# A change to a kernel

A Trainium2 kernel in raw Bass. Each change is traced through the code before it is run; then its result is given, and at the end why.

## The inputs

From the reference program:

~~~python
kernel_name = 'mk_seq_postln_d1_jaxref_r8_f0c93c'
~~~

The reference program's inputs, by name, type and shape:

~~~text
L0_attn_x: float32 [8, 512, 256]
L0_attn_Wq: float32 [16, 256, 16]
L0_attn_bq: float32 [16, 16]
L0_attn_Wk: float32 [16, 256, 16]
L0_attn_bk: float32 [16, 16]
L0_attn_Wv: float32 [16, 256, 16]
L0_attn_bv: float32 [16, 16]
L0_attn_Wo: float32 [256, 256]
L0_attn_bo: float32 [256]
L0_ffn_gate_w: float32 [256, 768]
L0_ffn_up_w: float32 [256, 768]
L0_ffn_down_w: float32 [768, 256]
L0_ffn_gate_scale: float32 [768]
L0_ffn_up_scale: float32 [768]
L0_ffn_down_scale: float32 [256]
~~~

## The kernel

This version passes the check below. Parts that the changes do not touch are left out, as marked.

~~~python
import concourse.bass as bass
from concourse import mybir
from concourse.alu_op_type import AluOpType as ALU
from contextlib import ExitStack
F32 = mybir.dt.float32
F32R = mybir.dt.float32r
BF16 = mybir.dt.bfloat16
FP8 = mybir.dt.float8e4
ACT = mybir.ActivationFunctionType
AX = mybir.AxisListType
def layer(nc, x, xT_in, wq, bq, wk, bk, wv, bv, wo, bo, gate_w, up_w, down_w, gate_s, up_s, down_s, out):
    B, T, C = x.shape
    D = 16
    H = C // D
    HG = 4
    G = H // HG
    P = 128
    TB = T // P
    KC = C // P
    I = gate_w.shape[1]
    IC = I // P
    SCALE = float(D) ** -0.5
    EPS = 1e-5
    NP = 6
    RM, RP = 2, 2 + NP * D
    MG = 5
    RA = RP + -(-P // MG)
    R0 = RP // 32 * 32
    HW = 32
# ... lines 30 to 36 left out
    NU = 10
    NM = 6
    q_scratch = nc.dram_tensor("q_scratch", (2, NP, D, H // 2, T), BF16, kind="Internal").ap()
    k_scratch = nc.dram_tensor("k_scratch", (2, NP, D, H // 2, T), BF16, kind="Internal").ap()
    m_scratch = nc.dram_tensor("m_scratch", (G, TB, RM, HG, P), BF16, kind="Internal").ap()
    ctx = ExitStack()
    with ctx:
        def sb(name, shape, dt=F32):
            return ctx.enter_context(nc.sbuf_tensor(name, shape, dt))
        def sem(name):
            return ctx.enter_context(nc.semaphore(name))
# ... lines 48 to 50 left out
        w_q, w_k, w_v, w_o = (sb(n, [P, KC, C]) for n in ("w_q", "w_k", "w_v", "w_o"))
        b_q, b_k = sb("b_q", [P, KC]), sb("b_k", [P, KC])
        b_v, b_o, s_down = sb("b_v", [P, C]), sb("b_o", [P, C]), sb("s_down", [P, C])
# ... lines 54 to 57 left out
        stats = sb("stats", [P, TB, 6])
# ... lines 59 to 62 left out
        mask_q, mask_k = sb("mask_q", [P, P], BF16), sb("mask_k", [P, P], BF16)
# ... lines 64 to 69 left out
        warm, act_warm = sb("warm", [P, T], BF16), sb("act_warm", [P, TB])
# ... lines 71 to 75 left out
        def carve(cols, dt=F32):
            return place[0].enter_context(nc.sbuf_tensor(next(names), [P, cols], dt))[:, :]
        xT = carve(2 * KC * T).rearrange("p (z k t) -> p z k t", z=2, k=KC)
        part = carve(4 * 3 * T, BF16).rearrange("p (n a t) -> p n a t", n=4, a=3)
        rest = carve(2 * T).rearrange("p (z t) -> p z t", z=2)
        q_st = carve(H * T, BF16).rearrange("p (g h t) -> p g h t", g=G, h=HG)
        k_st = carve(H * T, BF16).rearrange("p (g h t) -> p g h t", g=G, h=HG)
        v_st = carve(2 * TB * H * HW).rearrange("p (z b h w) -> p z b h w", z=2, b=TB, h=H)
# ... lines 84 to 86 left out
        probs = carve(NU * T).rearrange("p (u t) -> p u t", u=NU)
# ... lines 88 to 93 left out
        y_sum = carve(TB * C).rearrange("p (b c) -> p b c", b=TB)
# ... lines 95 to 97 left out
        f_full = carve(3 * T).rearrange("p (z t) -> p z t", z=3)
        f_h, f_l = (carve(2 * IC * T, F32R).rearrange("p (z k t) -> p z k t", z=2, k=IC) for _ in range(2))
        ps = ctx.enter_context(nc.psum_tensor("ps", [P, 8, T], F32))
        MX, TM, YB, MB = 2, 5, 6, 7
        max_bf = ps[:, TM, :].bitcast(BF16)
        row_halves = [ps[0:RM, bank, :].bitcast(BF16) for bank in (0, YB)]
        GATE, UP, DOWN = (2, 3, 0), (4, 5, 1), 6
        HT = ((MB, UP[0]), (UP[1], GATE[1]))
        LAST = (2, 7)
        resid_v = resid[:, :].rearrange("p (n b c) -> p n b c", n=B, b=TB)
        means_v = means[:, :].rearrange("p (n b) -> p n b", n=B)
        rstd_v = rstd[:, :].rearrange("p (n b) -> p n b", n=B)
        q_in, k_in, bias_in = sem("q_in"), sem("k_in"), sem("bias_in")
        const_in, late_in, scales_in = sem("const_in"), sem("late_in"), sem("scales_in")
        warm_ready, act_warmed, zeros_loaded = sem("warm_ready"), sem("act_warmed"), sem("zeros_loaded")
        pool_const = sem("pool_const")
        mask_filled, mask_filled_late = sem("mask_filled"), sem("mask_filled_late")
        dve_const = sem("dve_const")
        xT_loaded = [sem("xT_loaded0"), sem("xT_loaded1")]
# ... lines 117 to 122 stand in the diff
        v_full, v_raw, v_out = sem("v_full"), sem("v_raw"), sem("v_out")
        stack_loaded = [sem(f"stack_loaded{g}") for g in range(G)]
        max_full, max_taken = sem("max_full"), sem("max_taken")
        mhi_ready, mpart_ready = sem("mhi_ready"), sem("mpart_ready")
        mT_full, mT_out = sem("mT_full"), sem("mT_out")
        rows_full, rows_out = sem("rows_full"), sem("rows_out")
# ... lines 129 to 135 left out
        ynT_full, ynT_out = sem("ynT_full"), sem("ynT_out")
        xb_ready = sem("xb_ready")
        o_full, o_out = sem("o_full"), sem("o_out")
        st1_ready, mom_ready = sem("st1_ready"), sem("mom_ready")
        mom_copied, veps_ready, rstd_ready = sem("mom_copied"), sem("veps_ready"), sem("rstd_ready")
        quant, w_loaded = sem("quant"), [sem(f"w_loaded{m}") for m in range(3)]
# ... lines 142 to 148 stand in the diff
        stored = sem("stored")
        def wait(eng, s, value):
            if value > 0:
                eng.wait_ge(s, value)
        ONES = 1.0019378662109375
        def fill_mask(eng, stack, rows, g):
            return eng.tensor_copy(stack[R0:RA, g:g + 2].rearrange("p g h (b t) -> p (g h b) t", b=TB),
                                   rows[R0:RA, :].unsqueeze(1).to_broadcast([RA - R0, 2 * HG * TB, P]))
        WIDTH = [T] * (B - 1) + [T // 2]
# ... lines 158 to 163 stand in the diff
            at = (h - heads[0]) * (T if i > 1 else P * (i + 1))
            return MX + 2 * (u % 2) + at // T, at % T
        def prob_cols(j, h):
# ... lines 167 to 175 stand in the diff
                eng.dma_start(stack[row:row + D * len(run), g], src).then_inc(stack_loaded[g], 16)
                row += D * len(run)
        def stack_count(n):
            return 96 + 48 * n
        def parts_count(n):
            return 32 + 48 * n
        def groups_done(n, t):
            return NU * (G * n + 2 * t + 2)
        def attention_over(eng):
            for s, count in [(st_full, NU * W), (max_full, NM * W), (pv_done, 2 * W), (mT_full, W),
                             (late_in, 16 * NLATE), (scales_in, 16 * NSCALE)]:
                eng.wait_ge(s, count)
            for k in range(4):
                eng.wait_ge(part_stored[k], parts_count(B - 1))
                eng.wait_ge(lo_ready[k], B)
                eng.wait_ge(mrow_stored[k], 16 * (B if k else B - 1))
        @block.sync
        def _(sp):
            def part_rows(n, k, a, b, step=1):
                return (q_scratch, k_scratch)[k % 2][k // 2, a:b:step].rearrange("a d h t -> (d h) a t")
            def first_parts(k):
                sp.wait_ge(mid_ready[k], 1)
                rows = part_rows(0, k, 0, 2) if k % 2 else part_rows(0, k, 0, 4, 3)
                sp.dma_start(rows, part[:, k, 0:2, :]).then_inc(part_stored[k], 16)
                sp.wait_ge(lo_ready[k], 1)
                rows = part_rows(0, k, 2, 3) if k % 2 else part_rows(0, k, 5, 6)
                sp.dma_start(rows, part[:, k, 2:3, :]).then_inc(part_stored[k], 16)
            def store_parts(n, k):
                for g in (2 * (k // 2), 2 * (k // 2) + 1):
                    sp.wait_ge(stack_loaded[g], stack_count(n - 1))
                sp.wait_ge(mid_ready[k], n + 1)
                if k % 2 == 0:
                    sp.dma_start(part_rows(n, k, 0, 3), part[:, k, 0:1, :].to_broadcast([P, 3, T])).then_inc(part_stored[k], 16)
                    sp.dma_start(part_rows(n, k, 3, 5), part[:, k, 1:2, :].to_broadcast([P, 2, T])).then_inc(part_stored[k], 16)
                    sp.wait_ge(lo_ready[k], n + 1)
                    sp.dma_start(part_rows(n, k, 5, 6), part[:, k, 2:3, :]).then_inc(part_stored[k], 16)
                else:
                    sp.dma_start(part_rows(n, k, 3, 5), part[:, k, 0:2, :]).then_inc(part_stored[k], 16)
                    sp.dma_start(part_rows(n, k, 5, 6), part[:, k, 0:1, :]).then_inc(part_stored[k], 16)
                    sp.wait_ge(lo_ready[k], n + 1)
                    sp.dma_start(part_rows(n, k, 0, 3), part[:, k, :, :]).then_inc(part_stored[k], 16)
            def load_stack(n, g):
                t, heads = g // 2, slice(HG * (g % 2), HG * (g % 2) + HG)
                sp.wait_ge(st_full, NU * (G * (n - 1) + g + 1))
                for stack, scratch, k in ((q_st, q_scratch, 2 * t), (k_st, k_scratch, 2 * t + 1)):
                    sp.wait_ge(part_stored[k], parts_count(n))
                    sp.dma_start(stack[RM:RP, g], scratch[t, :, :, heads, :].rearrange("a d h t -> (a d) h t")).then_inc(stack_loaded[g], 16)
                sp.dma_start(q_st[0:RM, g], zero_rows[:, :].unsqueeze(1).to_broadcast([RM, HG, T])).then_inc(stack_loaded[g], 16)
            def store_mrow(n, g):
                sp.wait_ge(mT_out, n * G + g + 1)
                sp.dma_start(m_scratch[g].rearrange("i a h p -> (i a h) p"), mrow[0:TB * RM * HG, :]).then_inc(mrow_stored[g], 16)
            def load_mrow(n, g):
                sp.wait_ge(mrow_stored[g], (n + 1 if g else n) * 16)
                sp.dma_start(q_st[0:RM, g].rearrange("a h (i p) -> a h i p", i=TB),
                             m_scratch[g].rearrange("i a h p -> a h i p")).then_inc(mrow_loaded[g], 16)
            def load_xT(n):
                wait(sp, v_full, 2 * (n - 1))
                wait(sp, qk_full, 4 * (n - 1))
                sp.dma_start(xT[:, n % 2], xT_in[n]).then_inc(xT_loaded[n % 2], 16)
            def load_x(n):
                sp.dma_start(resid_v[:, n], x[n].rearrange("(b p) c -> p b c", p=P)).then_inc(x_loaded[n % 2], 16)
            def load_raw(m):
                w, q = ((gate_w, KC), (up_w, KC), (down_w, IC))[m]
# ... lines 239 to 257 stand in the diff
            sp.wait_ge(part_stored[2], parts_count(0))
            load_first(sp, q_st, q_scratch, FIRST_Q, 2)
            load_first(sp, q_st, q_scratch, FIRST_Q, 3)
            for n in range(B):
                nxt = n + 1 < B
                if n:
                    load_stack(n, 3)
                store_mrow(n, 1)
                load_mrow(n, 1)
                if n == 0:
                    sp.dma_start(w_o[:], wo.rearrange("(k p) n -> p k n", p=P)).then_inc(late_in, 16)
                    sp.dma_start(b_o[:], bo.partition_broadcast(P)).then_inc(late_in, 16)
                if nxt:
# ... lines 271 to 279 stand in the diff
                    load_x(0)
                store_mrow(n, 3)
                load_mrow(n, 3)
                if nxt:
                    store_parts(n + 1, 2)
# ... lines 285 to 287 left out
                if nxt:
                    store_mrow(n + 1, 0)
                    load_stack(n + 1, 2)
# ... lines 291 to 294 left out
                if n == 1:
                    sp.dma_start(s_down[:], down_s.partition_broadcast(P)).then_inc(scales_in, 16)
                    for dst, src in ((s_gate, gate_s), (s_up, up_s)):
                        sp.dma_start(dst[:], src).then_inc(scales_in, 16)
# ... lines 299 to 307 left out
        def _(pool):
            pool.memset(mask_q[:], 0.0).then_inc(pool_const, 1)
            pool.memset(mask_k[:], 0.0).then_inc(pool_const, 1)
            pool.memset(ident_bf[:], 0.0).then_inc(pool_const, 1)
            pool.memset(ident[:], 0.0).then_inc(pool_const, 1)
            pool.memset(half[:], -0.5).then_inc(pool_const, 1)
            done = [5]
            def refill(tile, fill, compare, base, pattern, channel):
                pool.wait_ge(pool_const, done[0])
                pool.affine_select(out=tile, in_=tile, compare_op=compare, fill=fill, base=base,
                                   pattern=pattern, channel_multiplier=channel).then_inc(pool_const, 1)
                done[0] += 1
            for a in range(MG):
                refill(mask_q[:], 2.0 ** (-24 * a), ALU.not_equal, MG * RP - a, [[1, P]], -MG)
            for e in range(MG):
                refill(mask_k[:], -2.0 ** (24 * e - 4), ALU.not_equal, MG * RP - e, [[1, P]], -MG)
            refill(mask_k[:], -2.0 ** (24 * MG - 4), ALU.is_ge, MG - 1 - MG * RP, [[-1, P]], MG)
            refill(ident_bf[:], 1.0, ALU.not_equal, 0, [[-1, P]], 1)
# ... lines 326 to 331 stand in the diff
                    pool.wait_ge(late_in, 16 * NLATE)
                r = resid_v[:, n]
                pool.tensor_tensor(r, r, b_o[:].unsqueeze(1).to_broadcast([P, TB, C]), ALU.add).then_inc(xb_ready, 1)
            def lo_part(n, k):
                pool.wait_ge(mid_ready[k], n + 1)
                pool.tensor_tensor(part[:, k, 2, :], rest[:, k % 2, :], part[:, k, 1, :], ALU.subtract).then_inc(lo_ready[k], 1)
            def mask_units(w, first, last, blocks, pattern):
                pool.wait_ge(exp_done, NU * w + last + 1)
# ... lines 340 to 344 left out
            pool.wait_ge(const_in, 16 * NCONST)
            for n in range(2):
                for v in range(2):
                    pool.wait_ge(v_raw, 2 * n + v + 1)
                    y = v_st[:, n, 2 * v:2 * v + 2, :, 0:D]
                    pool.tensor_tensor(y, y, b_v[:].rearrange("p (h d) -> p h d", h=H).unsqueeze(1).to_broadcast([P, 2, H, D]),
                                       ALU.add).then_inc(v_out, 1)
# ... lines 352 to 367 left out
            def f_lo(n, j):
                ic, cols = chunk(n, j)
                pool.wait_ge(fhi_ready, n * IC + j + 1)
                pool.tensor_tensor(f_l[:, n % 2, ic, cols], f_full[:, j % 3, 0:WIDTH[n]], f_h[:, n % 2, ic, cols].bitcast(F32),
                                   ALU.subtract).then_inc(flo_ready, 1)
            def take_rstd2(n, tbs=slice(0, TB)):
                pool.wait_ge(veps2_ready, n + 1 + (1 if tbs.start else 0))
                pool.tensor_tensor(rstd2[:, tbs], veps2[:, tbs], half[:, tbs], ALU.pow).then_inc(rstd2_ready, 1)
            for ic in range(IC):
                f_lo(0, ic)
                if ic == 5:
                    take_rstd(B - 1)
            for n in range(B - 1):
                for ic in range(IC - 1):
# ... lines 382 to 388 stand in the diff
        @block.scalar
        def _(act):
            def hi_part(n, k, bank=MB):
                bias = (b_q if k % 2 == 0 else b_k)[:, k // 2:k // 2 + 1]
                if n:
                    act.wait_ge(part_stored[k], parts_count(n - 1))
                act.wait_ge(qk_full, n * 4 + k + 1)
                act.activation(part[:, k, 0, :], ps[:, bank, :], ACT.Identity, bias=bias).then_inc(hi_ready, 1)
            def mid_part(n, k, src=None):
                act.wait_ge(rest_ready, n * 4 + k + 1)
                act.activation(part[:, k, 1, :], rest[:, k % 2, :] if src is None else src, ACT.Copy).then_inc(mid_ready[k], 1)
            def first_v(n, v, bank):
                act.wait_ge(v_full, 2 * n + v + 1)
                act.activation(v_st[:, n, 2 * v:2 * v + 2, :, 0:D], ps[:, bank, :].rearrange("p (b h d) -> p b h d", b=2, h=H),
                               ACT.Copy).then_inc(v_raw, 1)
            def empty_mT(w):
# ... lines 405 to 407 left out
                act.activation(mrow[0:TB * RM * HG, :], max_bf[0:TB * RM * HG, 0:P], ACT.Copy).then_inc(mT_out, 1)
            def empty_ynT(n, c, bank=TM):
                act.wait_ge(ynT_full, n * 2 + c + 1)
                wait(act, o_full, n * 2)
                act.activation(ynT[:, c, :], ps[:, bank, :], ACT.Copy).then_inc(ynT_out, 1)
            def exps(w, u):
# ... lines 414 to 418 left out
                act.activation(probs[:, u, :], ps[:, u % 2, :], ACT.Exp, scale=SCALE).then_inc(exp_done, 1)
            def empty_y(w):
                act.wait_ge(pv_done, 2 * w + 2)
                wait(act, yt_full, w)
                act.activation(yT, ps[:, YB, :], ACT.Copy).then_inc(yT_out, 1)
            def h_hi(n, par, c, bank):
# ... lines 425 to 446 stand in the diff
            for v in range(2):
                first_v(1, v, v)
            act.wait_ge(mask_filled, 4)
            act.wait_ge(part_stored[3], parts_count(0))
            for g in (2, 3):
                load_first(act, k_st, k_scratch, FIRST_K, g)
            act.wait_ge(rows_full, 1)
            act.activation(q_st[0:RM, 0, 0:2, :].rearrange("a h t -> a (h t)"), row_halves[0], ACT.Copy).then_inc(mT_out, 1)
            for n in range(B):
                for g in range(G):
# ... lines 457 to 486 left out
                    if last_n and g == 2:
                        for k in range(4):
                            act.wait_ge(part_stored[k], parts_count(B - 1))
                            act.wait_ge(lo_ready[k], B)
                        for c in range(KC):
                            h_hi(0, 0, c, HT[0][c])
            def silu(n, j):
                ic, _ = chunk(n, j)
                act.wait_ge(gu_full, n * IC + j + 1)
                wait(act, f_ready, n * IC + j - 2)
                act.activation(sgate[:, j % 3, 0:WIDTH[n]], ps[:, GATE[j % 3], 0:WIDTH[n]], ACT.Silu,
                               scale=s_gate[:, ic:ic + 1]).then_inc(sg_ready, 1)
            def f_hi(n, j):
                ic, cols = chunk(n, j)
                act.wait_ge(f_ready, n * IC + j + 1)
                wait(act, down_full, (n - 1) * 2)
                act.activation(f_h[:, n % 2, ic, cols], f_full[:, j % 3, 0:WIDTH[n]], ACT.Copy).then_inc(fhi_ready, 1)
            for n in range(B):
                for ic in range(IC if n + 1 < B else 2 * IC):
                    if n == 0 and ic == 3:
                        empty_ynT(B - 1, 1, MB)
                    if n > 0 and n + 1 < B and ic == 4:
                        for c in range(KC):
                            h_hi(n + 1, 1 - n % 2, c, DOWN + c)
# ... lines 511 to 514 left out
                    silu(n, ic)
                    if n == 0 and ic == 1:
                        empty_y(W - 1)
                        attention_over(act)
                    if ic:
                        f_hi(n, ic - 1)
# ... lines 521 to 536 stand in the diff
                                         part[:, k, 0, :], ALU.add, ALU.subtract).then_inc(rest_ready, 1)
            def first_lo(k):
                dve.wait_ge(mid_ready[k], 1)
                dve.tensor_tensor(part[:, k, 2, :], probs[:, k, :], part[:, k, 1, :], ALU.subtract).then_inc(lo_ready[k], 1)
            def rest_part(n, k):
                if n > 1 or k > 1:
                    dve.wait_ge(lo_ready[(k + 2) % 4], n if k < 2 else n + 1)
                dve.wait_ge(hi_ready, n * 4 + k + 1)
                dve.scalar_tensor_tensor(rest[:, k % 2, :], ps[:, MB, :], (b_q, b_k)[k % 2][:, k // 2:k // 2 + 1],
                                         part[:, k, 0, :], ALU.add, ALU.subtract).then_inc(rest_ready, 1)
# ... lines 547 to 575 left out
            def take_max(w, u):
# ... lines 577 to 581 left out
                if i > 1:
                    src = ps[:, bank:bank + 2, 0:P * (i + 1)]
                elif i == 1:
                    src = ps[:, bank:bank + 2, :].rearrange("p b (h t) -> p (b h) t", h=2)
                else:
                    src = ps[:, bank, :].rearrange("p (h t) -> p h t", h=HG)
# ... lines 588 to 594 left out
            def normalize_y(w):
# ... lines 596 to 599 left out
                dve.reciprocal(rsum, y[:, :, :, D]).then_inc(sum_ready, 1)
                dve.wait_ge(sum_ready, w + 1)
                wait(dve, ynT_full, n * 2)
                dve.tensor_tensor(yn[:, :, HG * D * g:HG * D * (g + 1)].rearrange("p b (h d) -> p b h d", h=HG),
                                  y[:, :, :, 0:D], rsum.unsqueeze(3).to_broadcast([P, TB, HG, D]), ALU.mult).then_inc(yn_ready, 1)
            def empty_v(n, v, bank=MB):
                dve.wait_ge(v_full, n * 2 + v + 1)
                wait(dve, pv_done, 2 * G * (n - 1))
                dve.tensor_tensor(v_st[:, n % 2, 2 * v:2 * v + 2, :, 0:D],
                                  ps[:, bank, :].rearrange("p (b h d) -> p b h d", b=2, h=H),
                                  b_v[:].rearrange("p (h d) -> p h d", d=D).unsqueeze(1).to_broadcast([P, 2, H, D]),
                                  ALU.add).then_inc(v_out, 1)
            def empty_o(n, v):
# ... lines 613 to 615 left out
                dve.tensor_tensor(r, ps[:, MB, :].rearrange("p (b c) -> p b c", b=2), r, ALU.add).then_inc(o_out, 1)
            def take_stats(n, tb):
# ... lines 618 to 620 left out
                dve.bn_stats(stats[:, tb, :], resid_v[:, n, tb, :]).then_inc(st1_ready, 1)
            def take_moments(n):
                dve.wait_ge(st1_ready, (n + 1) * TB)
                for tb in range(TB):
                    dve.bn_aggr(moments[:, tb, :], stats[:, tb, :]).then_inc(mom_ready, 1)
                wait(dve, rstd_ready, n)
                dve.wait_ge(mom_ready, (n + 1) * TB)
                dve.tensor_scalar(veps[:], moments[:, :, 1], EPS, None, ALU.add).then_inc(veps_ready, 1)
                dve.tensor_copy(means_v[:, n], moments[:, :, 0]).then_inc(mom_copied, 1)
            def norm_in(n):
                dve.wait_ge(rstd_ready, n + 1)
                dve.wait_ge(mom_copied, n + 1)
                for tb in range(TB):
                    r = resid_v[:, n, tb, :]
                    dve.tensor_scalar(r, r, means_v[:, n, tb:tb + 1], rstd_v[:, n, tb:tb + 1],
                                      ALU.subtract, ALU.mult).then_inc(h_ready, 1)
# ... lines 637 to 649 stand in the diff
                    if w and u == 0:
                        dve.wait_ge(mT_full, 1)
                        dve.tensor_copy(q_st[0:RM, 0, 2:4, :].rearrange("a h t -> a (h t)"), row_halves[1]).then_inc(rows_out, 1)
                split_max(w)
            for n in range(B):
                for g in range(G):
# ... lines 656 to 701 left out
                    if last_n and g == 2:
                        for k in range(4):
                            dve.wait_ge(part_stored[k], parts_count(B - 1))
                            dve.wait_ge(lo_ready[k], B)
# ... lines 706 to 710 left out
            def fuse(n, j):
                ic, _ = chunk(n, j)
                dve.wait_ge(sg_ready, n * IC + j + 1)
                wait(dve, flo_ready, n * IC + j - 2)
                dve.scalar_tensor_tensor(f_full[:, j % 3, 0:WIDTH[n]], ps[:, UP[j % 3], 0:WIDTH[n]], s_up[:, ic:ic + 1],
                                         sgate[:, j % 3, 0:WIDTH[n]], ALU.mult, ALU.mult).then_inc(f_ready, 1)
            dve.wait_ge(st_full, NU * W)
            dve.wait_ge(scales_in, 16 * NSCALE)
            fuse(0, 0)
            normalize_y(W - 1)
            attention_over(dve)
            def sum_out(n, v):
                dve.wait_ge(down_full, n * 2 + v + 1)
# ... lines 724 to 734 stand in the diff
            def out_stats(n, v):
                wait(dve, mom2_ready, n * TB)
                dve.wait_ge(ysum_ready, n * 2 + v + 1)
                for tb in (2 * v, 2 * v + 1):
                    dve.bn_stats(stats[:, tb, :], y_sum[:, tb, :]).then_inc(st2_ready, 1)
            def out_moments(n, tbs=range(TB)):
                dve.wait_ge(st2_ready, n * TB + tbs[-1] + 1)
                for tb in tbs:
                    dve.bn_aggr(moments2[:, tb, :], stats[:, tb, :]).then_inc(mom2_ready, 1)
                dve.wait_ge(mom2_ready, n * TB + tbs[-1] + 1)
                part_b = slice(tbs[0], tbs[-1] + 1)
                dve.tensor_scalar(veps2[:, part_b], moments2[:, part_b, 1], EPS, None, ALU.add).then_inc(veps2_ready, 1)
            def norm_out(n, tbs=range(TB)):
                dve.wait_ge(rstd2_ready, n + 1 + (1 if tbs[0] else 0))
                wait(dve, stored, n * 16)
                for tb in tbs:
                    dve.tensor_scalar(y_out[:, tb, :], y_sum[:, tb, :], moments2[:, tb, 0:1], rstd2[:, tb:tb + 1],
                                      ALU.subtract, ALU.mult).then_inc(y_ready, 1)
# ... lines 753 to 761 left out
            for n in range(B - 1):
# ... lines 763 to 770 left out
                sum_out(n, 0)
                sum_out(n, 1)
                fuse(n + 1, 3)
                if nxt2:
                    for c in range(KC):
                        h_lo(n + 2, par, c, DOWN + c)
                out_stats(n, 0)
                out_stats(n, 1)
# ... lines 779 to 784 stand in the diff
            sum_out(B - 1, 0)
            fuse(B - 1, IC + 3)
            fuse(B - 1, IC + 4)
# ... lines 788 to 795 stand in the diff
        @block.tensor
        def _(pe):
            OUT = {"qk": (rest_ready, 4), "v": (v_out, 2), "ynT": (ynT_out, 2), "o": (o_out, 2), "hT": (hlo_ready, 2)}
            last = [None]
            def take_bank(n, kind, idx):
                if last[0] is not None:
                    ln, lkind, lidx = last[0]
                    s_out, per = OUT[lkind]
                    pe.wait_ge(s_out, ln * per + lidx + 1)
                last[0] = (n, kind, idx)
            def halves(half):
                return range(2) if half is None else (half,)
            def project_qk(n, k, half=None, bank=MB):
                if not half:
                    if bank == MB:
                        take_bank(n, "qk", k)
                    pe.wait_ge(xT_loaded[n % 2], (n // 2 + 1) * 16)
                wt, t = (w_q, w_k)[k % 2], k // 2
                for c in halves(half):
                    m = pe.matmul(ps[:, bank, :], wt[:, c, P * t:P * t + P], xT[:, n % 2, c, :], start=c == 0, stop=c == KC - 1)
                if half != 0:
                    m.then_inc(qk_full, 1)
            def project(half, v, xs, weights, full_sem, bank=MB):
                for q in halves(half):
                    tb = 2 * v + q
# ... lines 821 to 825 left out
            def project_v(n, v, half=None, bank=MB):
                if not half and bank == MB:
                    take_bank(n, "v", v)
                if not half:
                    pe.wait_ge(xT_loaded[n % 2], (n // 2 + 1) * 16)
                project(half, v, xT[:, n % 2], w_v, v_full, bank)
# ... lines 832 to 858 left out
            def project_o(n, v, half=None):
# ... lines 860 to 864 left out
                for q in range(2):
                    tb = 2 * v + q
# ... lines 867 to 891 left out
            def scores(w, u):
# ... lines 893 to 899 left out
                if u < HG:
                    parts = ((u, 0, 0),)
                elif u < 2 * HG:
                    parts = ((u - HG, 1, 0), (u - HG, 3, 3 * P))
                else:
                    parts = ((2 * (u - 2 * HG), 2, 0), (2 * (u - 2 * HG) + 1, 2, 2 * P))
# ... lines 906 to 943 left out
            def gate_up(n, j):
                ic, cols = chunk(n, j)
                if j == 0:
                    pe.wait_ge(hlo_ready, (n + 1) * 2)
                if (n, j) == (0, 1):
                    pe.wait_ge(hlo_ready, 4)
                wait(pe, f_ready, n * IC + j - 2)
                for wt, bank in ((w_gate, GATE[j % 3]), (w_up, UP[j % 3])):
                    for c in range(KC):
                        for hT in (hT_h, hT_l):
                            m = pe.matmul(ps[:, bank, 0:WIDTH[n]], wt[:, c, P * ic:P * ic + P], hT[:, n % 2, c, cols],
                                          start=c == 0 and hT is hT_h, stop=c == KC - 1 and hT is hT_l)
                m.then_inc(gu_full, 1)
            def keep_warm(count):
# ... lines 958 to 985 stand in the diff
                if n + 1 < B and g in (0, 2):
                    project_qk(n + 1, g + i, half)
                elif n and g == 1:
                    project_o(n - 1, i, half)
                elif 0 < n < B - 1 and g == 3:
                    project_v(n + 1, i, half)
                elif n + 1 == B and g > 1 and half == 0:
# ... lines 993 to 1057 left out
            def down(n, par, nxt):
# ... lines 1059 to 1061 left out
                pe.wait_ge(hlo_ready, (n + 2) * 2 if nxt else B * 2)
# ... lines 1063 to 1067 left out
                for tb in range(TB if nxt else 2):
                    for ic in range(IC):
                        if tb == 0:
                            pe.wait_ge(flo_ready, n * IC + ic + 1)
                        m = one(tb, ic, ps[:, DOWN + tb // 2, C * (tb % 2):C * (tb % 2) + C])
                    if tb % 2:
                        m.then_inc(down_full, 1)
            def last_down():
                n = B - 1
# ... lines 1077 to 1092 stand in the diff
            gate_up(0, 5)
            pe.wait_ge(yT_out, W)
            pe.wait_ge(o_out, B * 2)
            for n in range(B - 1):
                par, nxt2 = n % 2, n + 2 < B
                for ic in range(3):
                    gate_up(n + 1, ic)
                down(n, par, True)
                gate_up(n + 1, 3)
# ... lines 1102 to 1111 left out
def kernel(**inputs):
# ... lines 1113 to 1115 left out
    from concourse.bass_utils import run_bass_kernel_spmd as run
    a = {n[3:]: np.ascontiguousarray(v) for n, v in inputs.items()}
    for n in ("attn_Wq", "attn_Wk"):
        h, c, d = a[n].shape
        a[n] = np.ascontiguousarray(a[n].reshape(2, h // 2, c, d).transpose(2, 0, 3, 1)).reshape(c, -1)
    for n in ("attn_bq", "attn_bk"):
        h, d = a[n].shape
        a[n] = np.ascontiguousarray(a[n].reshape(2, h // 2, d).transpose(0, 2, 1)).reshape(-1)
    a["attn_Wv"] = np.ascontiguousarray(a["attn_Wv"].transpose(1, 0, 2)).reshape(a["attn_Wv"].shape[1], -1)
# ... lines 1125 to 1130 stand in the diff
    names = ["attn_x", "attn_xT", "attn_Wq", "attn_bq", "attn_Wk", "attn_bk", "attn_Wv", "attn_bv", "attn_Wo", "attn_bo",
             "ffn_gate_w", "ffn_up_w", "ffn_down_w", "ffn_gate_scale", "ffn_up_scale", "ffn_down_scale"]
    args = [nc.dram_tensor("in_" + n, a[n].shape, mb.dt.from_np(a[n].dtype), kind="ExternalInput").ap() for n in names]
    out = nc.dram_tensor("out", a["attn_x"].shape, mb.dt.float32, kind="ExternalOutput").ap()
    layer(nc, *args, out)
    r = run(nc, [{"in_" + n: a[n] for n in names}], core_ids=[0])
    return r.results[0]["out"]
~~~

## The check

Each version is built for the chip and then run in the instruction-level simulator with its race detector on. The run must end, and the outputs must be finite and agree with the reference within bounds. A version can fail by a data race, a semaphore race, a deadlock, NaN or inf, wrong values, a read of memory that it has not written, or a refusal by the build. The simulator fills memory that was never written with NaN and refuses most reads of bytes that still belong to an earlier tile.

## Change 1, to the kernel above

~~~diff
--- before.py
+++ after.py
@@ -117,6 +117,8 @@
         x_loaded = [sem("x_loaded0"), sem("x_loaded1")]
         qk_full, hi_ready = sem("qk_full"), sem("hi_ready")
         rest_ready = sem("rest_ready")
+        qk_full_a, hi_ready_a, rest_ready_a, mid_ready_a = (sem(f"{n}_a") for n in ("qk_full", "hi_ready", "rest_ready", "mid_ready"))
+        v_ones = sem("v_ones")
         mid_ready = [sem(f"mid_ready{k}") for k in range(4)]
         lo_ready = [sem(f"lo_ready{k}") for k in range(4)]
         part_stored = [sem(f"part_stored{k}") for k in range(4)]
@@ -142,7 +144,8 @@
         h_ready, t_full = sem("h_ready"), sem("t_full")
         hhi_ready, hlo_ready = sem("hhi_ready"), sem("hlo_ready")
         gu_full, sg_ready, f_ready = sem("gu_full"), sem("sg_ready"), sem("f_ready")
-        fhi_ready, flo_ready = sem("fhi_ready"), sem("flo_ready")
+        fhi_ready, flo_ready, flo_last = sem("fhi_ready"), sem("flo_ready"), sem("flo_last")
+        down_last, last_scaled, last_summed = sem("down_last"), sem("last_scaled"), sem("last_summed")
         down_full, down_out = sem("down_full"), sem("down_out")
         ysum_ready, veps2_ready, rstd2_ready = sem("ysum_ready"), sem("veps2_ready"), sem("rstd2_ready")
         st2_ready, mom2_ready, y_ready = sem("st2_ready"), sem("mom2_ready"), sem("y_ready")
@@ -158,6 +161,8 @@
         def chunk(n, j):
             return j % IC, slice(T // 2 * (j // IC), T // 2 * (j // IC) + T // 2) if n == B - 1 else slice(0, T)
         block = ctx.enter_context(nc.Block())
+        HALF = (slice(0, T // 2), slice(T // 2, T))
+        FIRST_BANK = ((MX, 0), (MX + 1, 1))
         MAXIMA = ((3, (0, 1)), (2, (0, 1)), (3, (2, 3)), (2, (2, 3)), (1, (0, 1, 2, 3)), (0, (0, 1, 2, 3)))
         def max_cols(u, h):
             i, heads = MAXIMA[u]
@@ -167,9 +172,9 @@
             return ((h, 0), (HG + h, 0), (2 * HG + h // 2, 2 * P * (h % 2)), (HG + h, 3 * P))[j]
         FIRST_Q = ((0, 0, 0), (3, 3), (5,))
         FIRST_K = ((0, 1, 2), (0, 1), (0,))
-        def load_first(eng, stack, scratch, parts, g):
-            row = RM
-            for run in parts:
+        def load_first(eng, stack, scratch, parts, g, first=0, last=2):
+            row = RM + D * sum(len(run) for run in parts[:first])
+            for run in parts[first:last + 1]:
                 src = scratch[g // 2, run[0]:run[-1] + 1, :, HG * (g % 2):HG * (g % 2) + HG, :].rearrange("a d h t -> d a h t")
                 if run[0] == run[-1]:
                     src = src.to_broadcast([D, len(run), HG, T])
@@ -239,19 +244,22 @@
                 sp.dma_start(w_raw[m][:].rearrange("p (k n) -> p k n", k=q),
                              w.rearrange("(k p) n -> p k n", p=P)).then_inc(w_loaded[m], 16)
             load_xT(0)
-            for dst, src in ((b_q, bq), (b_k, bk)):
-                sp.dma_start(dst[:], src).then_inc(bias_in, 16)
+            sp.dma_start(w_k[:].rearrange("p k n -> p (k n)"), wk).then_inc(k_in, 16)
             sp.wait_ge(dve_const, 1)
             sp.dma_start(q_st[0:RM].rearrange("p g h t -> p (g h) t"),
                          zero_rows[:, :].unsqueeze(1).to_broadcast([RM, G * HG, T])).then_inc(zeros_loaded, 16)
-            sp.dma_start(w_v[:], wv.rearrange("(k p) n -> p k n", p=P)).then_inc(const_in, 16)
+            sp.dma_start(w_v[:].rearrange("p k n -> p (k n)"), wv).then_inc(const_in, 16)
             sp.dma_start(b_v[:], bv.partition_broadcast(P)).then_inc(const_in, 16)
             load_xT(1)
             first_parts(0)
             first_parts(1)
             sp.wait_ge(mask_filled, 2)
             sp.wait_ge(part_stored[0], parts_count(0))
-            load_first(sp, q_st, q_scratch, FIRST_Q, 0)
+            load_first(sp, q_st, q_scratch, FIRST_Q, 0, 0, 1)
+            sp.wait_ge(mask_filled, 3)
+            sp.wait_ge(part_stored[1], parts_count(0))
+            load_first(sp, k_st, k_scratch, FIRST_K, 0, 0, 1)
+            sp.wait_ge(stack_loaded[0], stack_count(0))
             first_parts(2)
             first_parts(3)
             load_first(sp, q_st, q_scratch, FIRST_Q, 1)
@@ -271,9 +279,11 @@
                     store_parts(n + 1, 0)
                     store_parts(n + 1, 1)
                 store_mrow(n, 2)
-                if nxt:
+                if n and nxt:
                     load_stack(n + 1, 0)
                 load_mrow(n, 2)
+                if not n:
+                    load_stack(1, 0)
                 if nxt:
                     load_stack(n + 1, 1)
                 if n == 0:
@@ -326,6 +336,10 @@
             refill(ident[:], 1.0, ALU.not_equal, 0, [[-1, P]], 1)
             assert done[0] == CONSTS
             pool.memset(k_st[0:RM, 2:G].rearrange("p g h t -> p (g h t)").bitcast(F32), ONES).then_inc(mask_filled_late, 1)
+            for z in range(2):
+                pool.memset(v_st[:, z, :, :, D:HW], 0.0).then_inc(v_ones, 1)
+                pool.wait_ge(v_ones, 2 * z + 1)
+                pool.memset(v_st[:, z, :, :, D:D + 1], 1.0).then_inc(v_ones, 1)
             def add_bias(n):
                 pool.wait_ge(x_loaded[n % 2], (n // 2 + 1) * 16)
                 if n == 0:
@@ -382,7 +396,7 @@
                     f_lo(n + 1, ic)
                 take_rstd2(n)
                 f_lo(n + 1, IC - 1)
-            for j in range(IC, 2 * IC):
+            for j in range(IC, 2 * IC - 1):
                 f_lo(B - 1, j)
             for v in range(2):
                 take_rstd2(B - 1, slice(2 * v, 2 * v + 2))
@@ -425,22 +439,41 @@
                 act.wait_ge(t_full, n * 2 + c + 1)
                 wait(act, gu_full, (n - 1) * IC)
                 act.activation(hT_h[:, par, c, :], ps[:, bank, :], ACT.Copy).then_inc(hhi_ready, 1)
-            act.dma_start(w_q[:], wq.rearrange("(k p) n -> p k n", p=P)).then_inc(q_in, 16)
-            act.dma_start(w_k[:], wk.rearrange("(k p) n -> p k n", p=P)).then_inc(k_in, 16)
+            act.dma_start(w_q[:].rearrange("p k n -> p (k n)"), wq).then_inc(q_in, 16)
+            for dst, src in ((b_q, bq), (b_k, bk)):
+                act.dma_start(dst[:], src).then_inc(bias_in, 16)
             act.wait_ge(warm_ready, 1)
             act.activation(act_warm[:], warm[:, 0:TB], ACT.Identity).then_inc(act_warmed, 1)
             act.wait_ge(bias_in, 32)
-            for m in (0, 1):
-                hi_part(0, m, MX + m)
-            for m in (0, 1):
-                mid_part(0, m, probs[:, m, :])
+            def first_hi(k, v):
+                act.wait_ge(qk_full if v else qk_full_a, k + 1)
+                act.activation(part[:, k, 0, HALF[v]], ps[:, FIRST_BANK[k][v], HALF[v]], ACT.Identity,
+                               bias=(b_q, b_k)[k][:, 0:1]).then_inc(hi_ready if v else hi_ready_a, 1)
+            def first_mid(k, v):
+                if v:
+                    act.wait_ge(rest_ready, k + 1)
+                    act.activation(part[:, k, 1, HALF[v]], probs[:, k, HALF[v]], ACT.Copy).then_inc(mid_ready[k], 1)
+                else:
+                    act.wait_ge(rest_ready_a, k + 1)
+                    act.activation(part[:, k, 1, HALF[v]], probs[:, k, HALF[v]], ACT.Copy).then_inc(mid_ready_a, 1)
+            first_hi(0, 0)
+            first_hi(0, 1)
+            first_mid(0, 0)
+            first_hi(1, 0)
+            first_mid(0, 1)
+            first_hi(1, 1)
+            first_mid(1, 0)
+            first_mid(1, 1)
             for m in (2, 3):
                 hi_part(0, m, MX + m)
+            act.wait_ge(mask_filled, 2)
+            act.wait_ge(part_stored[0], parts_count(0))
+            load_first(act, q_st, q_scratch, FIRST_Q, 0, 2)
+            act.wait_ge(mask_filled, 3)
+            act.wait_ge(part_stored[1], parts_count(0))
+            load_first(act, k_st, k_scratch, FIRST_K, 0, 2)
             for m in (2, 3):
                 mid_part(0, m, probs[:, m, :])
-            act.wait_ge(mask_filled, 3)
-            act.wait_ge(part_stored[1], parts_count(0))
-            load_first(act, k_st, k_scratch, FIRST_K, 0)
             first_v(0, 0, YB)
             first_v(0, 1, MB)
             load_first(act, k_st, k_scratch, FIRST_K, 1)
@@ -521,16 +554,12 @@
                 f_hi(n, ic)
         @block.vector
         def _(dve):
+            dve.memset(warm[:], 0.0).then_inc(warm_ready, 1)
             dve.memset(zero_rows[:], 0.0).then_inc(dve_const, 1)
-            dve.memset(warm[:], 0.0).then_inc(warm_ready, 1)
             dve.memset(k_st[0:RM, 0:2].rearrange("p g h t -> p (g h t)").bitcast(F32), ONES).then_inc(dve_const, 1)
             dve.wait_ge(pool_const, 5 + MG)
             for g in (0, 2):
                 fill_mask(dve, q_st, mask_q, g).then_inc(mask_filled, 1)
-            for z in range(2):
-                dve.memset(v_st[:, z, :, :, D:HW], 0.0).then_inc(dve_const, 1)
-                dve.wait_ge(dve_const, 2 * z + 3)
-                dve.memset(v_st[:, z, :, :, D:D + 1], 1.0).then_inc(dve_const, 1)
             def first_rest(k):
                 dve.wait_ge(hi_ready, k + 1)
                 dve.scalar_tensor_tensor(probs[:, k, :], ps[:, MX + k, :], (b_q, b_k)[k % 2][:, k // 2:k // 2 + 1],
@@ -637,13 +666,33 @@
             def h_lo(n, par, c, bank):
                 dve.wait_ge(hhi_ready, n * 2 + c + 1)
                 dve.tensor_tensor(hT_l[:, par, c, :], ps[:, bank, :], hT_h[:, par, c, :].bitcast(F32), ALU.subtract).then_inc(hlo_ready, 1)
-            for k in (0, 2):
+            def half_rest(k, v):
+                dve.wait_ge(hi_ready if v else hi_ready_a, k + 1)
+                dve.scalar_tensor_tensor(probs[:, k, HALF[v]], ps[:, FIRST_BANK[k][v], HALF[v]], (b_q, b_k)[k][:, 0:1],
+                                         part[:, k, 0, HALF[v]], ALU.add, ALU.subtract).then_inc(rest_ready if v else rest_ready_a, 1)
+            def half_lo(k, v):
+                if v:
+                    dve.wait_ge(mid_ready[k], 1)
+                else:
+                    dve.wait_ge(mid_ready_a, k + 1)
+                d = dve.tensor_tensor(part[:, k, 2, HALF[v]], probs[:, k, HALF[v]], part[:, k, 1, HALF[v]], ALU.subtract)
+                if v:
+                    d.then_inc(lo_ready[k], 1)
+            half_rest(0, 0)
+            half_rest(0, 1)
+            half_lo(0, 0)
+            half_rest(1, 0)
+            half_lo(0, 1)
+            half_rest(1, 1)
+            half_lo(1, 0)
+            half_lo(1, 1)
+            dve.wait_ge(pool_const, 6 + 2 * MG)
+            fill_mask(dve, k_st, mask_k, 0).then_inc(mask_filled, 1)
+            for k in (2, 3):
                 first_rest(k)
-                first_rest(k + 1)
+            fill_mask(dve, k_st, mask_k, 2).then_inc(mask_filled, 1)
+            for k in (2, 3):
                 first_lo(k)
-                first_lo(k + 1)
-                dve.wait_ge(pool_const, 6 + 2 * MG)
-                fill_mask(dve, k_st, mask_k, k).then_inc(mask_filled, 1)
             for w in range(2):
                 for u in range(NM):
                     take_max(w, u)
@@ -724,11 +773,7 @@
                 if v == 0:
                     wait(dve, y_ready, n * TB)
                 y = y_sum[:, 2 * v:2 * v + 2]
-                if n + 1 < B or v == 0:
-                    down_v = ps[:, DOWN + v, :].rearrange("p (b c) -> p b c", b=2)
-                else:
-                    down_v = ps[:, LAST[0]:LAST[1] + 1:LAST[1] - LAST[0], 0:C]
-                dve.tensor_tensor(y, down_v,
+                dve.tensor_tensor(y, ps[:, DOWN + v, :].rearrange("p (b c) -> p b c", b=2),
                                   s_down[:].unsqueeze(1).to_broadcast([P, 2, C]), ALU.mult).then_inc(down_out, 1)
                 dve.wait_ge(down_out, n * 2 + v + 1)
                 dve.tensor_tensor(y, y, resid_v[:, n, 2 * v:2 * v + 2], ALU.add).then_inc(ysum_ready, 1)
@@ -779,6 +824,19 @@
                 fuse(n + 1, 4)
                 out_moments(n)
                 fuse(n + 1, 5)
+            def last_f_lo():
+                n, j = B - 1, 2 * IC - 1
+                ic, cols = chunk(n, j)
+                dve.wait_ge(fhi_ready, n * IC + j + 1)
+                dve.tensor_tensor(f_l[:, n % 2, ic, cols], f_full[:, j % 3, 0:WIDTH[n]], f_h[:, n % 2, ic, cols].bitcast(F32),
+                                  ALU.subtract).then_inc(flo_last, 1)
+            def last_out(tb):
+                dve.wait_ge(down_last, tb - 1)
+                dve.tensor_tensor(y_sum[:, tb, :], ps[:, LAST[tb - 2], 0:C], s_down[:], ALU.mult).then_inc(last_scaled, 1)
+                dve.wait_ge(last_scaled, tb - 1)
+                dve.tensor_tensor(y_sum[:, tb, :], y_sum[:, tb, :], resid_v[:, B - 1, tb, :], ALU.add).then_inc(last_summed, 1)
+                dve.wait_ge(last_summed, tb - 1)
+                dve.bn_stats(stats[:, tb, :], y_sum[:, tb, :]).then_inc(st2_ready, 1)
             for j in range(IC, IC + 3):
                 fuse(B - 1, j)
             norm_out(B - 2)
@@ -788,8 +846,9 @@
             out_stats(B - 1, 0)
             fuse(B - 1, IC + 5)
             out_moments(B - 1, range(0, 2))
-            sum_out(B - 1, 1)
-            out_stats(B - 1, 1)
+            last_f_lo()
+            last_out(2)
+            last_out(3)
             out_moments(B - 1, range(2, TB))
             norm_out(B - 1, range(0, 2))
             norm_out(B - 1, range(2, TB))
@@ -958,28 +1017,34 @@
                 for _ in range(count):
                     pe.matmul(ps[:, MB, :], warm[:, 0:P], warm[:], start=True, stop=True)
             pe.wait_ge(warm_ready, 1)
-            keep_warm(10)
-            pe.wait_ge(q_in, 16)
-            project_qk(0, 0, None, MX)
-            pe.wait_ge(k_in, 16)
-            for k in range(1, 4):
+            keep_warm(7)
+            pe.wait_ge(xT_loaded[0], 16)
+            for k, w_in in ((0, q_in), (1, k_in)):
+                pe.wait_ge(w_in, 16)
+                for v in range(2):
+                    for c in range(KC):
+                        m = pe.matmul(ps[:, FIRST_BANK[k][v], HALF[v]], (w_q, w_k)[k][:, c, 0:P], xT[:, 0, c, HALF[v]], start=c == 0, stop=c == KC - 1)
+                    m.then_inc(qk_full if v else qk_full_a, 1)
+            for k in range(2, 4):
                 project_qk(0, k, None, MX + k)
             pe.wait_ge(const_in, 16 * NCONST)
             project_v(0, 0, None, YB)
             project_v(0, 1, None, MB)
             last[0] = (0, "v", 1)
+            pe.wait_ge(rest_ready, 2)
             project_v(1, 0, None, 0)
             pe.wait_ge(pool_const, CONSTS)
-            pe.wait_ge(dve_const, 6)
+            pe.wait_ge(dve_const, 2)
+            pe.wait_ge(v_ones, 4)
             pe.wait_ge(zeros_loaded, 16)
             pe.wait_ge(mask_filled, 3)
             pe.wait_ge(rest_ready, 4)
             for u in range(NM):
                 scores_max(0, u)
-                if u == 1:
-                    project_v(1, 1, None, 1)
-                elif u > 1:
-                    if u == 2:
+                if u in (1, 2):
+                    project_v(1, 1, u - 1, 1)
+                elif u > 2:
+                    if u == 3:
                         pe.wait_ge(v_raw, 2)
                     keep_warm(2)
             def work(n, g, i, half):
@@ -1077,16 +1142,20 @@
                 pe.wait_ge(f_ready, n * IC + IC + 4)
                 pe.wait_ge(down_out, n * 2)
                 for ic in range(IC):
-                    pe.wait_ge(flo_ready, n * IC + IC + ic + 1)
+                    if ic + 1 < IC:
+                        pe.wait_ge(flo_ready, n * IC + IC + ic + 1)
+                    else:
+                        pe.wait_ge(flo_last, 1)
                     for tb in (2, 3):
                         for f in (f_h, f_l):
                             m = pe.matmul(ps[:, LAST[tb - 2], 0:C], f[:, n % 2, ic, P * tb:P * tb + P], w_down[:, ic, :],
                                           start=ic == 0 and f is f_h, stop=ic == IC - 1 and f is f_l)
-                m.then_inc(down_full, 1)
+                        if ic + 1 == IC:
+                            m.then_inc(down_last, 1)
             gate_up(0, 2)
             transpose_y(W - 1)
+            gate_up(0, 3)
             transpose_yn(B - 1, 1)
-            gate_up(0, 3)
             project_o(B - 1, 0)
             gate_up(0, 4)
             project_o(B - 1, 1)
@@ -1125,6 +1194,9 @@
     a["attn_bv"] = a["attn_bv"].reshape(-1)
     for n in ("attn_bq", "attn_bk", "ffn_gate_scale", "ffn_up_scale"):
         a[n] = np.ascontiguousarray(a[n].reshape(-1, 128).T)
+    for n in ("attn_Wq", "attn_Wk", "attn_Wv"):
+        c = a[n].shape[0]
+        a[n] = np.ascontiguousarray(a[n].reshape(c // 128, 128, -1).transpose(1, 0, 2)).reshape(128, -1)
     b, t, c = a["attn_x"].shape
     a["attn_xT"] = np.ascontiguousarray(a["attn_x"].reshape(b, t, c // 128, 128).transpose(0, 3, 2, 1))
     nc = bacc.Bacc("TRN2", target_bir_lowering=False, num_devices=1)
~~~

### Trace

1. Hunks in order.
- New semaphores `qk_full_a`, `hi_ready_a`, `rest_ready_a`, `mid_ready_a`, `v_ones`, `flo_last`, `down_last`, `last_scaled`, `last_summed`.
- `HALF`; `FIRST_BANK` = ((2,0),(3,1)).
- `load_first` takes a range of runs.
- SP: loads `w_k`, flat `w_v`; runs 0..1 of group 0 for `q_st` and `k_st`; new wait on `stack_loaded[0]`.
- SP loop: `load_stack(1, 0)` moves after `load_mrow(0, 2)`.
- Pool: `v_st` memsets on `v_ones`; last `f_lo` removed.
- ACT: `w_q`, biases; half-width hi and mid for k=0,1; run 2 of both group-0 loads.
- DVE: `v_st` memsets removed; `half_rest`, `half_lo`; `sum_out` simplified; `last_f_lo`, `last_out`.
- PE: half projections into banks 2,0,3,1; new waits; `project_v(1, 1)` split; `last_down`; `gate_up(0, 3)` earlier.
- Host: weights laid out [128, KC*C].

2. Layouts and rows. The host reshape gives p, k, n order, matching `"p k n -> p (k n)"`. SP runs 0..1 cover rows 2..49 and 50..81. ACT's `first=2` starts at 2+16*5=82 and ends at 97; RP=98. Six DMAs give `stack_loaded[0]`=96=`stack_count(0)`. The rows are disjoint and complete.

3. Can SP's `wait_ge(stack_loaded[0], 96)` before `first_parts(2)` close a cycle? ACT's two loads need `mask_filled` 3 and `part_stored[0]`, `part_stored[1]` at 32. `first_parts(0)` and `(1)` come earlier on SP. DVE's third `fill_mask` follows `half_lo(1, 1)`, which needs `mid_ready[1]`, raised by ACT before its loads. `hi_part(0, 2..3)` needs `qk_full` 3 and 4, which PE raises without waiting on SP's later work. ACT waits for `part_stored[3]` only after its group-0 loads. No cycle.

4. Counts. `qk_full`: 1, 2 from the v=1 halves, then 3, 4. `hi_ready` and `rest_ready` follow the same order, so `n*4+k+1` holds later. The `_a` semaphores each have one engine and run 1, 2. `dve_const` now ends at 2, and PE waits for 2. SP's wait for 1 still means `zero_rows`. `v_ones` ends at 4.

5. PSUM banks 0 and 1. ACT reads bank 0 after `qk_full` 1, DVE after `hi_ready` 1. `project_v(1, 0, None, 0)` overwrites bank 0 behind `pe.wait_ge(rest_ready, 2)`, which follows both v=1 readers. Banks 2 and 3 are reused by `scores_max` behind `rest_ready` 4, issued after `half_rest(·, 0)` on DVE. Each half has its own bank, so `start=True` clears no open group (the Trainium skill, "PSUM — Partial Sum Buffer").

6. Do the stores of `part` cover the v=0 halves? `first_parts(k)` waits `mid_ready[k]`, raised by `first_mid(k, 1)`, which ACT issues after `first_mid(k, 0)`. `lo_ready[k]` rides on `half_lo(k, 1)`; `half_lo(k, 0)` has no increment and precedes it on DVE. The PSUM page gives those queues as strict FIFO, so the v=0 halves rest on queue order behind an engine-attached increment. For k=0, `half_rest(1, 0)` and others lie between.

7. The moved `v_st` memsets. Pool writes columns 16..31, then column 16 behind `v_ones` 1 or 3. ACT's `first_v` and Pool's bias add touch columns 0..15 only, which are different bytes. PE reads the ones column after `pe.wait_ge(v_ones, 4)`. For z=1 the wait for 3 needs all three earlier memsets, so it is unambiguous. Memset to SBUF is legal on Pool. The removed DVE waits on `dve_const` guarded only those memsets.

8. `load_stack(1, 0)` after `load_mrow(0, 2)`. It waits on `st_full` ≥ 10 and `part_stored` at 80, from `store_parts(1, 0..1)` already issued. The move only delays it, and `load_mrow(0, 2)` depends on nothing it produces. Waits are unchanged.

9. `last_f_lo`. `IC+5` = `2*IC-1` gives IC=6, j=11, ic=5, slot 2. The wait on `fhi_ready` n*6+12 needs ACT's final `f_hi(n, ic)`, which needs `f_ready` from `fuse(B-1, 11)`, issued earlier on DVE. `f_full` slot 2 is ordered through that chain. Does anyone still wait for `flo_ready` n*6+12? `fuse` needs at most n*6+9 and `last_down` at most n*6+11; Pool's `range(6, 11)` reaches n*6+11. Is the overwrite of `f_l` safe? `f_hi` waited on `down_full` (n-1)*2. The output `f_l` is F32R, a dtype DVE already writes in `h_lo` if `hT_l` shares it; that declaration is left out.

10. Tail deadlock? `out_moments(B-1, range(0,2))` waits only on DVE's own counts. PE's `last_down` waits `flo_last`, which DVE raises before `last_out` waits on `down_last`. Pool reaches `take_rstd2(B-1, 0:2)` after `f_lo(B-1, 10)`. `down_last` goes 1 for tb=2 and 2 for tb=3, matching `tb - 1`. `down_full` loses its last increment; `f_hi` needs (n-1)*2 and `sum_out(B-1, 0)` needs n*2+1. `st2_ready` reaches n*4+4 as `out_moments` expects.

11. `last_out(2)` reads bank 2 while tb=3 writes bank 7: different banks, and matmuls complete in order. Which waits went with `sum_out(B-1, 1)` and `out_stats(B-1, 1)`? `y_ready` applied to v=0 only, and `sum_out(B-1, 0)` still waits for n*4. The `mom2_ready` n*4 wait was already passed in `out_stats(B-1, 0)`. The chain inside `last_out` has a semaphore at every read after write. `resid_v` is long final.

12. `gate_up(0, 3)` before `transpose_yn(B-1, 1)`. It writes banks 2 and 4 behind `f_ready` 1 and needs `fuse(0, 0)`, which precedes `normalize_y(W-1)` on DVE. ACT's `empty_ynT(B-1, 1, MB)` at ic=3 waits for `ynT_full`; PE reaches the transpose after `gate_up(0, 3)`, which needs only `silu(0, 0)`. Does bank 4 still hold `HT[0][1]`? `gate_up(0, 1)` waited on `hlo_ready` 4. `transpose_y(W-1)` and `transpose_yn` are left out, so their banks cannot be checked; the order of `transpose_y` against `gate_up(0, 3)` is unchanged.

13. `project_v(1, 1, 0, 1)` and `(…, 1, 1)` at u=1, 2 share bank 1, with `scores_max` in between on banks 2 and 3. The `v_full` increment lies in omitted lines. `keep_warm` on MB now starts at u=3, behind `v_raw` 2. The first `keep_warm(7)` writes bank 7 only.

14. Weighing. No cycle, count mismatch or uncovered bank reuse was found in the printed lines. The riskiest new accesses are the reuse of banks 0 and 1, closed by `pe.wait_ge(rest_ready, 2)`, and the DMA read of the half written by `half_lo(k, 0)`, closed only by the later `then_inc(lo_ready[k], 1)` on the same queue. A race report there is possible. The forecast is a pass.

Verdict before the run: it passes the check (chance of passing: 73 in 100).

### Result

The version passed the check.

## Why change 1 passed

A near version failed with a data race:

~~~text
PsumBankConflict: PSUM bank conflict (core 0): Activation READ(ps) and the earlier PE WRITE(ps) both use PSUM bank 2, partitions 0-31, and nothing orders them: the earlier instruction is PE instruction #11 and engine Activation is only synchronized with PE instructions through #9.
Prior Instruction I-4542 :  PE Matmult out=[dt.float32@ps_set+1280:[[4096, 128], [1, 256]]] in=[dt.float32@xT_set+768:[[2048, 128], [1, 256]], dt.float32@w_q_set+256:[[512, 128], [1, 128]]] start_tensor_calc=False stop_tensor_calc=True tile_size=(128, 128) tile_position=(0, 0)  update:S[qk_full]++1
[cut]
~~~

From that version to this one:

~~~diff
--- before.py
+++ after.py
@@ -163,4 +163,5 @@
         block = ctx.enter_context(nc.Block())
         HALF = (slice(0, T // 2), slice(T // 2, T))
+        FIRST_BANK = ((MX, 0), (MX + 1, 1))
         MAXIMA = ((3, (0, 1)), (2, (0, 1)), (3, (2, 3)), (2, (2, 3)), (1, (0, 1, 2, 3)), (0, (0, 1, 2, 3)))
         def max_cols(u, h):
@@ -447,5 +448,5 @@
             def first_hi(k, v):
                 act.wait_ge(qk_full if v else qk_full_a, k + 1)
-                act.activation(part[:, k, 0, HALF[v]], ps[:, MX + k, HALF[v]], ACT.Identity,
+                act.activation(part[:, k, 0, HALF[v]], ps[:, FIRST_BANK[k][v], HALF[v]], ACT.Identity,
                                bias=(b_q, b_k)[k][:, 0:1]).then_inc(hi_ready if v else hi_ready_a, 1)
             def first_mid(k, v):
@@ -668,5 +669,5 @@
             def half_rest(k, v):
                 dve.wait_ge(hi_ready if v else hi_ready_a, k + 1)
-                dve.scalar_tensor_tensor(probs[:, k, HALF[v]], ps[:, MX + k, HALF[v]], (b_q, b_k)[k][:, 0:1],
+                dve.scalar_tensor_tensor(probs[:, k, HALF[v]], ps[:, FIRST_BANK[k][v], HALF[v]], (b_q, b_k)[k][:, 0:1],
                                          part[:, k, 0, HALF[v]], ALU.add, ALU.subtract).then_inc(rest_ready if v else rest_ready_a, 1)
             def half_lo(k, v):
@@ -1023,5 +1024,5 @@
                 for v in range(2):
                     for c in range(KC):
-                        m = pe.matmul(ps[:, MX + k, HALF[v]], (w_q, w_k)[k][:, c, 0:P], xT[:, 0, c, HALF[v]], start=c == 0, stop=c == KC - 1)
+                        m = pe.matmul(ps[:, FIRST_BANK[k][v], HALF[v]], (w_q, w_k)[k][:, c, 0:P], xT[:, 0, c, HALF[v]], start=c == 0, stop=c == KC - 1)
                     m.then_inc(qk_full if v else qk_full_a, 1)
             for k in range(2, 4):
@@ -1031,4 +1032,5 @@
             project_v(0, 1, None, MB)
             last[0] = (0, "v", 1)
+            pe.wait_ge(rest_ready, 2)
             project_v(1, 0, None, 0)
             pe.wait_ge(pool_const, CONSTS)
~~~

The weak spot is the split of the first q and k projections into halves. `first_hi(k, 0)` waits only on `qk_full_a`, so ACT reads the first half while PE still writes the second. The rule is in the Trainium skill, "PSUM — Partial Sum Buffer": two engines on one bank and quadrant collide even on disjoint columns. The message agrees with it.

The near version kept both halves in `ps[:, MX + k, HALF[v]]`. I-4542 writes `ps_set+1280` = 2·512 + 256, the second half of bank 2, and raises `qk_full`. After the 7 matmuls of `keep_warm(7)`, #9 ends the first half and #11 ends the second. ACT, synchronized through #9, had seen only `qk_full_a`. The reader is cut from the message and is likely `first_hi(0, 0)`. In the kernel before the change, `hi_part` waited on `qk_full`, raised by the bank's last matmul.

`FIRST_BANK = ((MX, 0), (MX + 1, 1))` removes the conflict: first halves go to banks 2 and 3, second halves to banks 0 and 1, in the matmul, `first_hi` and `half_rest` alike. Banks 0 and 1 are later overwritten by `project_v(1, ...)`, and `pe.wait_ge(rest_ready, 2)` holds those writes behind both `half_rest(k, 1)` reads. A version without that wait alone was not run.

The trace in hindsight. Step 5 decided it, partly for a side reason: it valued separate banks because "`start=True` clears no open group", whereas the hazard was ACT reading a bank PE was writing.

Step 6 is false in "`half_rest(1, 0)` and others lie between": only that one instruction separates `half_lo(0, 0)` from `half_lo(0, 1)`. Step 12 is false in "needs only `silu(0, 0)`": `fuse(0, 0)` also follows waits on `st_full` and `scales_in`.

Step 9 inferred IC=6 and left the dtype of `hT_l` open; steps 12 and 13 rested on left-out lines. The pass settles for the check that the F32R output builds and that `half_lo(k, 0)` without an increment raises no race; the chip was not run.

To carry over. When a matmul output is split into column halves signalled by separate semaphores, check that the early reader's PSUM bank is not the one PE is still writing, since disjoint columns do not separate them. Then check that each borrowed bank's next writer waits for its last reader.
